# A change to a kernel

A Trainium2 kernel in raw Bass. Each change is traced through the code before it is run; then its result is given, and at the end why.

## The inputs

From the reference program:

~~~python
kernel_name = 'mk_lm_tower_d2_tok_ids512_r4_8be05c'
~~~

The reference program's inputs, by name, type and shape:

~~~text
x: int32 [4, 512]
L0_tok_W_emb: float32 [128, 50257]
L0_tok_W_pos: float32 [512, 128]
L0_attn_edge_index: int32 [2, 8192]
L0_attn_edge_attr: float32 [8192, 3]
L0_attn_q_w: float32 [128, 128]
L0_attn_q_b: float32 [128]
L0_attn_k_w: float32 [128, 128]
L0_attn_k_b: float32 [128]
L0_attn_v_w: float32 [128, 128]
L0_attn_v_b: float32 [128]
L0_attn_o_w: float32 [128, 128]
L0_attn_o_b: float32 [128]
L0_attn_eb_w: float32 [8, 3]
L0_attn_eb_b: float32 [8]
L0_ffn_Wg: float32 [128, 16]
L0_ffn_bg: float32 [16]
L0_ffn_We: float32 [16, 128, 128]
L0_ffn_be: float32 [16, 128]
L1_attn_W_in: float32 [128, 512]
L1_attn_conv_w: float32 [256, 4]
L1_attn_conv_b: float32 [256]
L1_attn_W_xproj: float32 [256, 40]
L1_attn_W_dt: float32 [8, 256]
L1_attn_b_dt: float32 [256]
L1_attn_A_log: float32 [256, 16]
L1_attn_D: float32 [256]
L1_attn_W_out: float32 [256, 128]
L1_attn_gamma: float32 [128]
L1_attn_beta: float32 [128]
L1_ffn_gate_w: float32 [128, 16]
L1_ffn_w1: float32 [16, 128, 512]
L1_ffn_b1: float32 [16, 512]
L1_ffn_w2: float32 [16, 512, 128]
L1_ffn_b2: float32 [16, 128]
L1_ffn_sw1: float32 [128, 512]
L1_ffn_sb1: float32 [512]
L1_ffn_sw2: float32 [512, 128]
L1_ffn_sb2: float32 [128]
~~~

## The kernel

This version passes the check below. Parts that the changes do not touch are left out, as marked.

~~~python
from contextlib import ExitStack
import numpy as np
import concourse.bass as bass
from concourse import mybir
F32 = mybir.dt.float32
BF16 = mybir.dt.bfloat16
F16 = mybir.dt.float16
I32 = mybir.dt.int32
U32 = mybir.dt.uint32
ACT = mybir.ActivationFunctionType
ALU = mybir.AluOpType
AX = mybir.AxisListType
P = 128
B, N, D = 4, 512, 128
T = B * N
NT = T // P
TB = N // P
H, HD = 8, 16
G = 4
NG = H // G
EDGES = 8192
EPS = 1e-5
EXPERTS0 = 16
DI, DS, DR, DC = 256, 16, 8, 4
NH = DI // P
E1, HID = 16, 512
CAP = T // E1
HC = HID // P
FAR = 1024.0
Q_PART = (0, 0, 0, 1, 1, 2)
K_PART = (0, 1, 2, 0, 1, 0)
NTERM = len(Q_PART)
Q_RUNS = ((0, 3, 0, 0), (3, 2, 1, 0), (5, 1, 2, 0))
K_RUNS = ((0, 3, 0, 1), (3, 2, 0, 1), (5, 1, 0, 0))
STACK_LOADS = len(Q_RUNS) + len(K_RUNS)
ROW_CB = NTERM * HD
ROW_MAX = ROW_CB + 3
ROWS_A, ROWS_B = ROW_MAX, ROW_MAX + 3
UNITS = B * H
QKV_BANK = (0, 3, 2, 5)
LAG = 7
SPAN = 1024
NSPAN = T // SPAN
SU = 4
ROUTE = D + E1
BITS = 30
STEPS = BITS // 2
LAST_NORMS = [("own", 0), ("own", 1), ("own", 2), ("next", 0), ("own", 3), ("next", 1), ("next", 2), ("next", 3)]
AHEAD = 5
A1, B1 = 16, 8
def slots():
# ... lines 52 to 55 left out
        def score(t, u=u, now=now):
            if u < UNITS:
                now.append(("score", u, t))
        def when(first, step, kind, count, v=v, now=now):
            if v >= first and (v - first) % step == 0 and (v - first) // step < count:
                now.append((kind, (v - first) // step, 0))
        score(0)
        if 0 <= v - G < UNITS:
            now.append(("pv", (v - G) // G, (v - G) % G))
        score(1)
        if u % G == 0 and 0 < u <= UNITS:
            now.append(("turn_max", u // G - 1, 0))
        if 0 <= v < UNITS:
            now.append(("prob", v, 0))
        score(2)
        if 0 <= v < UNITS:
            now.append(("prob", v, 1))
        score(3)
        if u < 2:
            now.append(("qkv", u + 2, 0))
        if 2 <= u < 4:
            now.append(("parts", u, 0))
        when(2 * G, G, "turn_out", UNITS // G)
        when(H + G + 2, H, "turn_back", B)
        when(H + G + 3, H, "project", B)
        when(H + G + 4, H, "normalise", B)
        when(H + G + 6, H, "norm", B)
        out.append(now)
    last = [["gate 0"], [], [], [], ["pick 0"], [], [],
            ["select 0", "select 1", "update 0", "update 1"],
            ["renorm 0", "expand 0", "renorm 1"], [], [],
            ["conv 0 0", "gate 1", "expand 1", "conv 0 1", "smooth 0", "pick 1", "conv 1 0", "select 2", "select 3",
             "update 2", "update 3", "reduce 0", "renorm 2", "renorm 3", "relu 0", "conv 1 1", "expand 2", "smooth 1",
             "expand 3", "conv 2 0", "reduce 1", "conv 2 1", "smooth 2", "relu 1", "conv 3 0", "reduce 2",
             "conv 3 1", "smooth 3", "relu 2"]]
    for now, more in zip(out[UNITS + LAG - 1:], last):
        for piece in more:
            kind, k, *half = piece.split()
            now.append((kind, int(k), int(half[0]) if half else 0))
    return out
SLOTS = slots()
X_BANK = (7, 7, 6, 7)
DT_BANK = (6, 5, 6, 0, 4, 5, 6, 7)
BANK_USES = ("turn_max", "turn_out", "turn_back", "project", "norm")
NORMED = {piece: k for k, piece in enumerate((p for now in SLOTS for p in now if p[0] in ("normalise", "renorm")),
                                             B + 1)}
BANK_USE = {piece: k for k, piece in enumerate(p for now in SLOTS for p in now if p[0] in BANK_USES)}
def tower_kernel(nc, ids, emb, pos, edges, wanted, absent, attrs, ebw, ident, identb, ones,
                 wq, wk, wv, wo, qb, kb, vb, ob,
                 lane, wg0, bg0, we0, be0,
                 w_in, conv_w, conv_b, w_x, c_pick, w_dt, b_dt, a_log, d_skip, w_out, gamma, beta,
                 gate_w, w1, b1, w2, b2, sw1, sb1, sw2, sb2,
                 same_expert, bit_values, before, onesb, run_start, a_iota, b_iota, tile_of, own_expert, own_a,
                 out):
    ctx = ExitStack()
    with ctx:
        def sb(name, shape, dt=F32, stack=ctx):
            return stack.enter_context(nc.sbuf_tensor(name, shape, dt))
        def sem(name):
            return ctx.enter_context(nc.semaphore(name))
        def dram(name, shape, dt=F32):
            return nc.dram_tensor(name, shape, dt, kind="Internal").ap()
        h = sb("h", [P, NT, D])
        xn = sb("xn", [P, NT, D])
        xT = sb("xT", [P, T])
        stats = sb("stats", [P, NT, 6])
        mv = sb("mv", [P, NT, 2])
        rstd = sb("rstd", [P, NT])
# ... lines 124 to 139 left out
        bdt_sb = sb("bdt_sb", [P, NH])
        a_sb = sb("a_sb", [P, NH, DS])
        ds_sb = sb("ds_sb", [P, NH])
        wout_sb = sb("wout_sb", [P, NH, D])
        gamma_sb = sb("gamma_sb", [P, D])
        beta_sb = sb("beta_sb", [P, D])
        ps = ctx.enter_context(nc.psum_tensor("ps", [P, 8, 512], F32))
# ... lines 147 to 201 left out
        sz = sb("sz", [P, NH, T], F32, mam)
        xc = sb("xc", [P, NH, T], F32, mam)
        dt = sb("dt", [P, NH, T], F32, mam)
        dtx = sb("dtx", [P, NH, T], F32, mam)
        dbl_mem = sb("dbl_mem", [P, 2, SPAN], F32, mam)
        dbl = dbl_mem[0:32].rearrange("p k n -> p (k n)")
        c_stack = sb("c_stack", [P, T], BF16, mam)
        c_mid = sb("c_mid", [P, B, N], BF16, mam)
        a_neg = sb("a_neg", [P, NH, DS], F32, mam)
        d_diag = sb("d_diag", [P, NH, P], F32, mam)
        decay = sb("decay", [P, 4, SPAN], F32, mam)
        drive = sb("drive", [P, 4, SPAN], F32, mam)
        state = sb("state", [P, 2, SPAN], F32, mam)
        read_out = sb("read_out", [P, 4, SPAN], F32, mam)
        conv = [a.rearrange("p k (j n) -> p k j n", n=N) for a in (read_out[:, 0:2], state[:])]
        b_mem = sb("b_mem", [P, 2, SPAN], F32, mam)
        b_row = (b_mem[:, 0, :], b_mem[:, 1, :], dbl_mem[:, 0, :], dbl_mem[:, 1, :])
        mam.close()
# ... lines 220 to 310 left out
        pads_set, xz_full, xi_done, z_done = sem("pads_set"), sem("xz_full"), sem("xi_done"), sem("z_done")
        conv_done, xc_done = sem("conv_done"), sem("xc_done")
        beta_added = sem("beta_added")
        c_rest_done, c_mid_done = sem("c_rest_done"), sem("c_mid_done")
        late_mid_done, late_c_done = sem("late_mid_done"), sem("late_c_done")
        dbl_full, dbl_done, c_cast, c_done = (
            sem(n) for n in ("dbl_full", "dbl_done", "c_cast", "c_done"))
        b_out = sem("b_out")
        dt_full, dt_abs, dt_relu, dt_log, dt_done, dtx_done = (
            sem(n) for n in ("dt_full", "dt_abs", "dt_relu", "dt_log", "dt_done", "dtx_done"))
        diag_done, edge_zero = sem("diag_done"), sem("edge_zero")
        row_b_in = [sem(f"row_b_in{j}") for j in range(SU)]
# ... lines 323 to 345 left out
        def tile_cols(i):
            return slice(i * P, (i + 1) * P)
# ... lines 348 to 361 left out
        def _(sp):
# ... lines 363 to 393 left out
            for g in range(UNITS // G):
# ... lines 395 to 398 left out
                if g == 1:
                    for dst, src in ((win_sb, w_in), (cw_sb, conv_w), (cvb_sb, conv_b), (wx_sb, w_x),
                                     (pick_sb, c_pick), (wdt_sb, w_dt), (bdt_sb, b_dt), (a_sb, a_log),
                                     (ds_sb, d_skip), (wout_sb, w_out), (gamma_sb, gamma), (beta_sb, beta)):
                        sp.dma_start(dst[:], src).then_inc(mamba_in, 16)
            def row_of(q, i, j):
                sp.wait_ge(drive_full, i * (NH * SU) + (q * NH * DS + NH * (j + 1)))
                sp.dma_start(b_row[j],
                             b_d[bass.ds(i * SU + j, 1), q * SPAN:(q + 1) * SPAN].partition_broadcast(P)
                             ).then_inc(row_b_in[j], 16)
            for b in range(B):
# ... lines 410 to 442 left out
        def _(pool):
# ... lines 444 to 447 left out
            def gather_tokens(b):
                for i in range(b * TB, (b + 1) * TB):
                    pool.indirect_dma_start(h[:, i, :], None, emb,
                                            bass.IndirectOffsetOnAxis(ids_sb[:, i:i + 1], 0)).then_inc(emb_in[b], 16)
# ... lines 452 to 502 left out
            for b in range(2):
                cols, rest, mid = slice(b * N, (b + 1) * N), c_rest[:, b, :], c_mid[:, b, :]
                pool.wait_ge(c_rest_done, b + 1)
                if not b:
                    pool.wait_ge(beta_added, 1)
# ... lines 508 to 515 left out
            for q in range(NSPAN):
# ... lines 517 to 523 left out
                with pool.Fori(0, DS // SU) as i:
                    for j in range(SU):
                        pool.wait_ge(row_b_in[j], i * 16 + (q * DS // SU + 1) * 16)
                        for half in range(NH):
                            n = NH * j + half
                            pool.wait_ge(dtx_done, NH * q + half + 1)
                            pool.wait_ge(scanned, i * (NH * SU) + (q * NH * DS + n + 1))
                            nc.gpsimd.tensor_tensor(drive[:, n % 4, :], dtx[:, half, q * SPAN:(q + 1) * SPAN],
                                                    b_row[j], ALU.mult).then_inc(drive_full, 1)
            for norm, b in LAST_NORMS:
# ... lines 534 to 544 left out
            def gather_rows(e):
                if e % B1 == 0:
                    pool.wait_ge(idx_done, e // B1 + 1)
                if e >= AHEAD:
                    pool.wait_ge(rows_turned, e - AHEAD + 1)
                pool.indirect_dma_start(rows[:, e, :], None, route_d,
                                        bass.IndirectOffsetOnAxis(idx_t[:, e:e + 1], 0)).then_inc(rows_in[e % AHEAD], 16)
            def add_rows(e):
                k = e // 2
                pool.wait_ge(routed_done, e + 1)
                if k:
                    pool.wait_ge(added[e % 2], 16 * k)
                elif e:
                    pool.wait_ge(zeroed, 17)
                else:
                    pool.wait_ge(base_out, 16)
                pool.indirect_dma_start((out, odd_d)[e % 2], bass.IndirectOffsetOnAxis(idx_t[:, e:e + 1], 0),
                                        routed[:, e, :], None, compute_op=ALU.add).then_inc(added[e % 2], 16)
# ... lines 563 to 571 left out
        def _(act):
            steps = [0]
            def link(ins):
                steps[0] += 1
                ins.then_inc(act_step, 1)
                act.wait_ge(act_step, steps[0])
            act.wait_ge(proj_in, 128)
            link(nc.scalar.mul(qb4[:], qb_sb[:], 1.0 / HD ** 0.5))
            def xT_copy(b):
                act.wait_ge(turned, b + 1)
                nc.scalar.copy(xT[:, b * N:(b + 1) * N], ps[:, 6 + b % 2, :]).then_inc(xT_done, 1)
            def qk_parts(b):
                act.wait_ge(qkv_full, b + 1)
                if b >= 2:
                    act.wait_ge(parts_done, b - 1)
                nc.scalar.activation(qk[:, b % 2, 0, :], ps[:, QKV_BANK[b], :], ACT.Identity, bias=qb4[:],
                                     scale=1.0 / HD ** 0.5)
                link(nc.scalar.activation(qk[:, b % 2, 1, :], ps[:, QKV_BANK[b] + 1, :], ACT.Identity,
                                          bias=kb_sb[:]))
                if b >= 2:
                    act.wait_ge(parts_out[b - 2], 16)
                nc.scalar.copy(qk_part[:, b % 2, :, 0, :], qk[:, b % 2]).then_inc(part_cast, 1)
                act.wait_ge(part_rest, b + 1)
                nc.scalar.copy(qk_part[:, b % 2, :, 1, :], qk_rest[:]).then_inc(part_cast, 1)
            xT_copy(0)
            xT_copy(1)
            qk_parts(0)
            qk_parts(1)
            xT_copy(2)
            xT_copy(3)
            act.wait_ge(cb_turned, 1)
            nc.scalar.copy(cb_row[:], ps[0:3 * H * TB, 7, 0:P // 2].bitcast(BF16)).then_inc(cb_rows, 1)
            def silus(b):
                act.wait_ge(xz_full, 2 * b + 1)
                for half in range(NH):
                    ins = nc.scalar.copy(xi[:, half, b, DC - 1:], ps[:, 2 + half, :])
                ins.then_inc(xi_done, 1)
                act.wait_ge(xz_full, 2 * b + 2)
                for half in range(NH):
                    ins = nc.scalar.activation(sz[:, half, b * N:(b + 1) * N], ps[:, 2 + NH + half, :], ACT.Silu)
                ins.then_inc(z_done, 1)
            def conv_silu(b):
                for half in range(NH):
                    act.wait_ge(conv_done, NH * b + half + 1)
                    nc.scalar.activation(xc[:, half, b * N:(b + 1) * N], conv[b % 2][:, half, 1, :], ACT.Silu,
                                         bias=cvb_sb[:, half:half + 1]).then_inc(xc_done, 1)
            def projected(b):
                act.wait_ge(dbl_full, b + 1)
                nc.scalar.copy(dbl[:, b * N:(b + 1) * N], ps[0:32, X_BANK[b], :]).then_inc(dbl_done, 1)
                nc.scalar.copy(c_stack[:, b * N:(b + 1) * N], ps[:, X_BANK[b], :]).then_inc(c_cast, 1)
            def dt_abs_of(b):
                for half in range(NH):
                    k = NH * b + half
                    act.wait_ge(dt_full, k + 1)
                    nc.scalar.activation(dt[:, half, b * N:(b + 1) * N], ps[:, DT_BANK[k], :], ACT.Abs,
                                         bias=bdt_sb[:, half:half + 1]).then_inc(dt_abs, 1)
            for now in SLOTS:
                for piece in now:
                    kind, k, j = piece
                    if kind in ("turn_max", "turn_back", "norm"):
                        act.wait_ge(bank_full, BANK_USE[piece] + 1)
                    if kind == "qkv":
                        qk_parts(k)
                    if kind == "turn_max":
                        if k >= 2:
                            act.wait_ge(max_in[k % 2], 16 * (k // 2))
                        nc.scalar.copy(nmax_row[:, k % 2, :],
                                       ps[0:3 * G * TB, 7, 0:P // 2].bitcast(BF16)).then_inc(bank_read, 1)
                    if kind == "prob":
                        g, hh = k // G, k % G
                        if hh == 0 and j == 0 and g >= 2:
                            act.wait_ge(pv_full, g - 1)
                        act.wait_ge(expo_full, 2 * k + j + 1)
                        nc.scalar.activation(probs[:, g % 2, hh, 2 * j:2 * j + 2, :],
                                             ps[:, 2 + 2 * j:4 + 2 * j, :], ACT.Exp).then_inc(expo_read, 1)
                    if kind == "pv" and j == G - 1:
                        act.wait_ge(pv_full, k + 1)
                        nc.scalar.copy(oT[:, k % 2, :], ps[:, 6, :]).then_inc(pv_read, 1)
                    if kind == "turn_back":
                        nc.scalar.copy(onT[:], ps[:, 7, :]).then_inc(bank_read, 1)
                    if kind == "norm":
                        nc.scalar.activation(xT[:, k * N:(k + 1) * N], ps[:, 7, :], ACT.Copy,
                                             accum_out=pooled[:, k:k + 1]).then_inc(bank_read, 1)
                    if kind == "gate":
                        act.wait_ge(gate_full, 2 * k + 2)
                        nc.scalar.activation(small[:, 32:48], small[:, 16:32], ACT.Exp, bias=small[:, 80:81],
                                             accum_out=small[:, 81:82]).then_inc(gate_exp, 1)
                    if kind == "renorm":
                        act.wait_ge(turned3, k + 1)
                        nc.scalar.copy(xT[:, k * N:(k + 1) * N], ps[:, k % 2, :]).then_inc(xT3_done, 1)
                    if kind == "expand":
                        silus(k)
                    if kind == "smooth":
                        conv_silu(k)
                    if kind == "reduce":
                        projected(k)
                        dt_abs_of(k)
            def log_of(q):
                act.wait_ge(dt_abs, NH * 2 * (q + 1))
                for half in range(NH):
                    d_ = dt[:, half, q * SPAN:(q + 1) * SPAN]
                    ins = nc.scalar.activation(d_, d_, ACT.Exp, scale=-1.0)
                if q == 0:
                    link(nc.scalar.activation(a_neg[:], a_sb[:], ACT.Exp))
                    link(nc.scalar.mul(a_neg[:], a_neg[:], -1.0))
                else:
                    link(ins)
                for half in range(NH):
                    d_ = dt[:, half, q * SPAN:(q + 1) * SPAN]
                    nc.scalar.activation(d_, d_, ACT.Ln, bias=1.0).then_inc(dt_log, 1)
            def decay_of(q, i, n):
                j, half = n // NH, n % NH
                act.wait_ge(dt_done, NH * q + half + 1)
                act.wait_ge(scanned, i * (NH * SU) + (q * NH * DS + n + 1))
                nc.scalar.activation(
                    decay[:, n % 4, :].rearrange("p (b n) -> p b n", n=N)[:, :, 1:],
                    dt[:, half, q * SPAN:(q + 1) * SPAN].rearrange("p (b n) -> p b n", n=N)[:, :, 1:],
                    ACT.Exp, scale=a_neg[:, half, bass.ds(i * SU + j, 1)]).then_inc(decay_full, 1)
            log_of(0)
            projected(3)
            act.wait_ge(edge_zero, 1)
            dt_abs_of(3)
            for n in range(NH * SU):
                decay_of(0, 0, n)
            log_of(1)
            for b in range(2, B):
                act.wait_ge(c_rest_done, b + 1)
                nc.scalar.copy(c_stack[64:96, b * N:(b + 1) * N], c_rest[64:96, b, :]).then_inc(late_mid_done, 1)
                nc.scalar.copy(c_mid[96:128, b, :], c_rest[96:128, b, :]).then_inc(late_mid_done, 1)
            with act.Fori(1, DS // SU) as i:
                for n in range(NH * SU):
                    decay_of(0, i, n)
            act.wait_ge(late_c_done, B - 2)
            for dst, src in ((gw_sb, gate_w), (same_sb, same_expert), (bits_sb, bit_values),
                             (before_sb, before), (onesb_sb, onesb), (start_sb, run_start), (ai_sb, a_iota),
                             (bi_sb, b_iota), (tile_sb, tile_of), (own_sb, own_expert), (own_a_sb, own_a), (sw1_sb, sw1),
                             (sw2_sb, sw2), (sb1_sb, sb1), (sb2_sb, sb2), (b1_sb, b1), (b2_sb, b2)):
                act.dma_start(dst[:], src).then_inc(moe_in, 16)
            with act.Fori(0, DS // SU) as i:
                for n in range(NH * SU):
                    decay_of(1, i, n)
            def xT_of(b):
                act.wait_ge(turned4, b + 1)
                nc.scalar.copy(xT[:, b * N:(b + 1) * N], ps[:, b, :]).then_inc(xT4_done, 1)
            for k, (norm, b) in enumerate(LAST_NORMS):
                if norm == "next" and b:
                    xT_of(b - 1)
                act.wait_ge(ln_shift, k + 1)
                for i in range(b * TB, (b + 1) * TB):
                    ins = nc.scalar.activation(xn[:, i, :], (xn if norm == "own" else h)[:, i, :], ACT.Identity,
                                               bias=shift[:, i:i + 1], scale=rstd[:, i:i + 1])
                ins.then_inc(ln_done, 1)
            xT_of(B - 1)
            act.wait_ge(shifted, 1)
            nc.scalar.activation(prob[:], logit[:], ACT.Exp).then_inc(exped, 1)
            act.sem_inc(shid_done, HC)
            act.wait_ge(moe_in, 16 * 17)
            act.sem_inc(shared_done, 1)
            with act.Fori(0, B) as i:
                for c in range(HC):
                    act.wait_ge(shid_full, i * HC + (c + 1))
                    act.wait_ge(sy_full, i + 1)
                    nc.scalar.activation(shid[:, c, :], ps[:, c, :], ACT.Gelu_apprx_tanh,
                                         bias=sb1_sb[:, c:c + 1]).then_inc(shid_done, 1)
                act.wait_ge(sy_full, i + 2)
                nc.scalar.activation(shared[:, bass.ds(i * N, N)], ps[:, 7, :], ACT.Copy).then_inc(shared_done, 1)
            act.wait_ge(hot_done, 1)
            nc.scalar.activation(val_b[:].rearrange("p e i k b -> p (e i) k b")[:, :, 0, :], hot_b[:], ACT.Copy,
                                 scale=lane_sb[:]).then_inc(val_done, 1)
            def rows_turn(e):
                act.wait_ge(rows_turned, e + 1)
                if e >= 2:
                    act.wait_ge(eh_full, e - 1)
                nc.scalar.copy(rowsT[:, e % 2, :], ps[:, 4 * (e % 2), 0:P]).then_inc(rowsT_done, 1)
# ... lines 746 to 755 left out
        def _(dve):
            steps = [0]
            norms = [0]
            def link(ins):
                steps[0] += 1
                ins.then_inc(dve_step, 1)
                dve.wait_ge(dve_step, steps[0])
            def norm_stats(b, src):
                for i in range(b * TB, (b + 1) * TB):
                    ins = nc.vector.bn_stats(stats[:, i, :], src[:, i, :])
                link(ins)
                for i in range(b * TB, (b + 1) * TB):
                    ins = nc.vector.bn_aggr(mv[:, i, :], stats[:, i, :])
                ins.then_inc(ln_mv, 1)
            def normalise(b, src):
                norms[0] += 1
                dve.wait_ge(ln_rstd, norms[0])
                for i in range(b * TB, (b + 1) * TB):
                    ins = nc.vector.tensor_scalar(xn[:, i, :], src[:, i, :], mv[:, i, 0:1], rstd[:, i:i + 1],
                                                  ALU.subtract, ALU.mult)
                ins.then_inc(ln_done, 1)
# ... lines 777 to 785 left out
            def embed(b):
                dve.wait_ge(emb_in[b], 16 * TB)
                link(nc.vector.tensor_tensor(h[:, b * TB:(b + 1) * TB, :], h[:, b * TB:(b + 1) * TB, :],
                                             pos_sb[:], ALU.add))
                norm_stats(b, h)
# ... lines 791 to 851 left out
            def pick(g):
                dve.wait_ge(gate_rows, g + 1)
                dve.wait_ge(lane_in, 16)
                link(nc.vector.tensor_copy(pick_b[:, g, :], ps[:, 6 * g, 32:36]))
                nc.vector.tensor_scalar(off_w[:, 2 * g:2 * g + 2], pick_b[:, g, 0:2], float(D), lane_sb[:], ALU.mult,
                                        ALU.add)
                nc.vector.tensor_copy(off_b[:, 2 * g:2 * g + 2], pick_b[:, g, 0:2]).then_inc(gate_off, 1)
            def gate_of(b):
                return pick_b[:, b // 2, 2 + b % 2:3 + b % 2]
            def update(b):
                hb = h[:, b * TB:(b + 1) * TB, :]
                dve.wait_ge(bias_in[b], 16)
                link(nc.vector.tensor_scalar(b_sel[:, 1, b, :], b_sel[:, 0, b, :], gate_of(b), None, ALU.mult))
                link(nc.vector.tensor_tensor(hb, hb, b_sel[:, 1, b:b + 1, :].to_broadcast([P, TB, D]), ALU.add))
                dve.wait_ge(y0_full, b + 1)
                link(nc.vector.tensor_tensor(hb, hb, ps[:, b % 2, :].rearrange("p (t d) -> p t d", t=TB), ALU.add))
                norm_stats(b, h)
            def convolve(b, halves):
                dve.wait_ge(xi_done, b + 1)
                for half in halves:
                    if b >= 2:
                        dve.wait_ge(xc_done, NH * (b - 2) + half + 1)
                    c0, c1 = conv[b % 2][:, half, 0, :], conv[b % 2][:, half, 1, :]
                    link(nc.vector.tensor_scalar(c0, xi[:, half, b, 0:N], cw_sb[:, half, 0:1], None, ALU.mult))
                    link(nc.vector.scalar_tensor_tensor(c1, xi[:, half, b, 1:1 + N], cw_sb[:, half, 1:2], c0,
                                                        ALU.mult, ALU.add))
                    link(nc.vector.scalar_tensor_tensor(c0, xi[:, half, b, 2:2 + N], cw_sb[:, half, 2:3], c1,
                                                        ALU.mult, ALU.add))
                    nc.vector.scalar_tensor_tensor(c1, xi[:, half, b, 3:3 + N], cw_sb[:, half, 3:4], c0,
                                                   ALU.mult, ALU.add).then_inc(conv_done, 1)
            def c_left_over(b):
                cols = slice(b * N, (b + 1) * N)
                dve.wait_ge(c_cast, b + 1)
                nc.vector.tensor_tensor(c_rest[:, b, :], ps[:, X_BANK[b], :], c_stack[:, cols],
                                        ALU.subtract).then_inc(c_rest_done, 1)
            def dt_relu_of(b):
                for half in range(NH):
                    k = NH * b + half
                    dve.wait_ge(dt_abs, k + 1)
                    nc.vector.tensor_scalar(dtx[:, half, b * N:(b + 1) * N], ps[:, DT_BANK[k], :],
                                            bdt_sb[:, half:half + 1], 0.0, ALU.add, ALU.max).then_inc(dt_relu, 1)
            for now in SLOTS:
                for piece in now:
                    kind, k, j = piece
                    if kind == "parts":
                        qkv_parts(k)
                    if kind == "score":
                        g, hh, n = k // G, k % G, TB * k + j
                        dve.wait_ge(scores_full, n + 1)
                        nc.vector.tensor_reduce(nmax[:, g % 2, hh * TB + j:hh * TB + j + 1], ps[:, n % 2, :],
                                                AX.X, ALU.max, negate=True).then_inc(scores_read, 1)
                        if hh == G - 1 and j == TB - 1:
                            dve.wait_ge(scores_read, TB * (k + 1))
                            m = nmax[:, g % 2]
                            link(nc.vector.tensor_copy(nmax_part[:, g % 2, 0], m))
                            link(nc.vector.tensor_tensor(nmax_rest[:], m, nmax_part[:, g % 2, 0], ALU.subtract))
                            link(nc.vector.tensor_copy(nmax_part[:, g % 2, 1], nmax_rest[:]))
                            nc.vector.tensor_tensor(nmax_part[:, g % 2, 2], nmax_rest[:], nmax_part[:, g % 2, 1],
                                                    ALU.subtract).then_inc(max_parts, 1)
                            dve.wait_ge(max_parts, g + 1)
                    if kind in ("turn_out", "project"):
                        dve.wait_ge(bank_full, BANK_USE[piece] + 1)
                    if kind == "turn_out":
                        g = k % NG
                        o = ps[:, 7, :].rearrange("p (t g e) -> p t g e", t=TB, g=G)
                        link(nc.vector.reciprocal(r_den[:], o[:, :, :, HD]))
                        nc.vector.tensor_tensor(
                            o_nat[:, :, g * G:(g + 1) * G, :], o[:, :, :, 0:HD],
                            r_den[:].rearrange("p t (g o) -> p t g o", o=1).to_broadcast([P, TB, G, HD]),
                            ALU.mult).then_inc(bank_read, 1)
                    if kind == "project":
                        hb = h[:, k * TB:(k + 1) * TB, :]
                        nc.vector.tensor_tensor(hb, hb, ps[:, 7, :].rearrange("p (t d) -> p t d", t=TB),
                                                ALU.add).then_inc(bank_read, 1)
                        dve.wait_ge(bank_read, BANK_USE[piece] + 1)
                        norm_stats(k, h)
                    if kind in ("normalise", "renorm"):
                        normalise(k, h)
                    if kind == "gate":
                        gate(k)
                    if kind == "pick":
                        pick(k)
                    if kind == "select":
                        dve.wait_ge(emb_in[k], 16 * (TB + 1))
                        nc.vector.tensor_scalar(w_sel[:, 1, k, :], w_sel[:, 0, k, :], gate_of(k), None,
                                                ALU.mult).then_inc(sel_done, 1)
                    if kind == "update":
                        update(k)
                    if kind == "conv":
                        if k == j == 0:
                            dve.wait_ge(mamba_in, 16 * 12)
                            dve.wait_ge(pads_set, 1)
                            for half in range(NH):
                                ins = nc.vector.tensor_scalar(d_diag[:, half, :], id_f[:], ds_sb[:, half:half + 1],
                                                              None, ALU.mult)
                            ins.then_inc(diag_done, 1)
                        convolve(k, (j,))
                    if kind == "relu":
                        c_left_over(k)
                        dt_relu_of(k)
            def dt_of(q, half):
                dve.wait_ge(dt_relu, NH * 2 * q + NH + half + 1)
                dve.wait_ge(xc_done, NH * 2 * q + NH + half + 1)
                dve.wait_ge(dt_log, NH * q + half + 1)
                d_, x_ = dt[:, half, q * SPAN:(q + 1) * SPAN], dtx[:, half, q * SPAN:(q + 1) * SPAN]
                nc.vector.tensor_tensor(d_, d_, x_, ALU.add).then_inc(dt_done, 1)
                dve.wait_ge(dt_done, NH * q + half + 1)
                nc.vector.tensor_tensor(x_, d_, xc[:, half, q * SPAN:(q + 1) * SPAN], ALU.mult).then_inc(dtx_done, 1)
            dve.sem_inc(scanned, 4)
            dve.sem_inc(read_full, NH)
            dt_of(0, 0)
            dt_of(0, 1)
            c_left_over(3)
            dt_relu_of(3)
            for q in range(NSPAN):
                with dve.Fori(0, DS // SU) as i:
                    for j in range(SU):
                        for half in range(NH):
                            n = NH * j + half
                            unit = q * NH * DS + n
                            dve.wait_ge(decay_full, i * (NH * SU) + (unit + 1))
                            dve.wait_ge(drive_full, i * (NH * SU) + (unit + 1 + NH * SU))
                            dve.wait_ge(read_full, i * (NH * SU) + (unit + 1))
                            nc.vector.tensor_tensor_scan(state[:, half, :], decay[:, n % 4, :], drive[:, n % 4, :],
                                                         0.0, ALU.mult, ALU.add).then_inc(scanned, 1)
                        dve.wait_ge(c_full, i * SU + (q * (DS + 1) + j + 1))
                        for half in range(NH):
                            unit = q * NH * DS + NH * j + half
                            dve.wait_ge(scanned, i * (NH * SU) + (unit + 5))
                            dve.wait_ge(y_added, i * (NH * SU) + (unit + 1))
                            nc.vector.tensor_tensor(read_out[:, (NH * j + half) % 4, :].rearrange("p (b n) -> p b n", n=N),
                                                    state[:, half, :].rearrange("p (b n) -> p b n", n=N),
                                                    ps[:, 4 + 2 * (j % 2):6 + 2 * (j % 2), :], ALU.mult
                                                    ).then_inc(read_full, 1)
                if q == 0:
                    dt_of(1, 0)
                dve.wait_ge(y_full, q + 1)
                for half in range(NH):
                    s_ = sz[:, half, q * SPAN:(q + 1) * SPAN].rearrange("p (b n) -> p b n", n=N)
                    nc.vector.tensor_tensor(s_, ps[:, 2 * half:2 * half + 2, :], s_, ALU.mult).then_inc(y_done, 1)
                if q == 0:
                    dt_of(1, 1)
            for norm, b in LAST_NORMS:
                xb, hb = xn[:, b * TB:(b + 1) * TB, :], h[:, b * TB:(b + 1) * TB, :]
                if norm == "own":
                    dve.wait_ge(out1_full, b + 1)
                    nc.vector.tensor_tensor(xb, xb, ps[:, 4 + b, :].rearrange("p (t d) -> p t d", t=TB),
                                            ALU.add).then_inc(out1_read, 1)
                    dve.wait_ge(out1_read, b + 1)
                    norm_stats(b, xn)
                else:
                    dve.wait_ge(ln_done, 3 * B + LAST_NORMS.index(("own", b)) + 1)
                    link(nc.vector.tensor_tensor(xb, xb, gamma_sb[:].rearrange("p (o d) -> p o d", o=1)
# ... lines 1005 to 1011 left out
            def over_e(a):
                return a.rearrange("p (i o) -> p i o", o=1).to_broadcast([P, NT, E1])
# ... lines 1014 to 1025 left out
                def bits(step, k0, k1):
                    return bits_sb[:, bass.ds(i * 4 + step, 1), k0:k1].rearrange("p o k -> p (o k)")
# ... lines 1028 to 1052 left out
            def over_i(a):
                return a.rearrange("p (e o) -> p e o", o=1).to_broadcast([P, E1, NT])
            def flat(a):
                return a.rearrange("p e i -> p (e i)")
            link(nc.vector.tensor_tensor(over[:], pe_t, over_i(thr_n[:]), ALU.is_gt))
            link(nc.vector.tensor_tensor(even[:], pe_t, over_i(thr_n[:]), ALU.is_equal))
            def runs(mask, k):
                link(nc.vector.tensor_tensor_scan(flat(run[:, k]), start_sb[:], flat(mask), 0.0, ALU.mult, ALU.add))
# ... lines 1061 to 1110 left out
            def expert_bias(e):
                dve.wait_ge(eh_full, e + 1)
                if e >= 2:
                    dve.wait_ge(eh_done, e - 1)
                nc.vector.tensor_tensor(pre[:, e % 2], ps[:, 1 + e % 2, :].rearrange("p (c n) -> p c n", c=HC),
                                        b1_sb[:, e, :].rearrange("p (c o) -> p c o", o=1).to_broadcast([P, HC, P]),
                                        ALU.add).then_inc(pre_done, 1)
# ... lines 1118 to 1125 left out
        def _(pe):
            mm, tr = nc.tensor.matmul, nc.tensor.transpose
            pe.wait_ge(const_in, 32)
            def turn(b):
                pe.wait_ge(ln_done, b + 1)
                if b >= 2:
                    pe.wait_ge(xT_done, b - 1)
                for i in range(TB):
                    ins = tr(ps[:, 6 + b % 2, tile_cols(i)], xn[:, b * TB + i, :], id_f[:])
                ins.then_inc(turned, 1)
# ... lines 1136 to 1164 left out
            pe.wait_ge(part_cast, 1)
            def project_x(b):
                pe.wait_ge(xc_done, NH * (b + 1))
                for half in range(NH):
                    ins = mm(ps[:, X_BANK[b], :], wx_sb[:, half, :], xc[:, half, b * N:(b + 1) * N],
                             start=(half == 0), stop=(half == NH - 1))
                ins.then_inc(dbl_full, 1)
            def project_dt(b):
                pe.wait_ge(dbl_done, b + 1)
                for half in range(NH):
                    k = NH * b + half
                    if DT_BANK[k] == X_BANK[b]:
                        pe.wait_ge(c_cast, b + 1)
                        pe.wait_ge(c_rest_done, b + 1)
                    mm(ps[:, DT_BANK[k], :], wdt_sb[:, tile_cols(half)], dbl[0:DR, b * N:(b + 1) * N],
                       start=True, stop=True).then_inc(dt_full, 1)
            for now in SLOTS:
                for piece in now:
# ... lines 1183 to 1214 left out
                    if kind == "pv":
                        b, g = k // NG, k % NG
                        pe.wait_ge(expo_read, 2 * G * (k + 1) - (1 if j < 2 else 0))
                        if k and j == 0:
                            pe.wait_ge(pv_read, k)
# ... lines 1220 to 1255 left out
                        pe.wait_ge(sel_done, k + 1)
                        if k >= 2:
                            pe.wait_ge(xT3_done, k - 1)
                        for t in range(TB):
                            ins = mm(ps[:, k % 2, tile_cols(t)], xT[:, k * N + t * P:k * N + (t + 1) * P],
                                     w_sel[:, 1, k, :], start=True, stop=True)
                        ins.then_inc(y0_full, 1)
                    if kind == "renorm":
                        pe.wait_ge(ln_done, NORMED[piece])
                        for t in range(TB):
                            ins = tr(ps[:, k % 2, tile_cols(t)], xn[:, k * TB + t, :], id_f[:])
                        ins.then_inc(turned3, 1)
                    if kind == "expand":
                        pe.wait_ge(xT3_done, k + 1)
                        if k == 0:
                            pe.wait_ge(mamba_in, 16 * 12)
                            pe.wait_ge(expo_read, 2 * UNITS)
                        for n in range(4):
                            if k:
                                pe.wait_ge(xi_done if n < 2 else z_done, k)
                            if k == 2 and n == 3:
                                pe.wait_ge(dt_abs, NH)
                                pe.wait_ge(dt_relu, NH)
                            ins = mm(ps[:, 2 + n, :], win_sb[:, tile_cols(n)], xT[:, k * N:(k + 1) * N], start=True,
                                     stop=True)
                            if n % 2:
                                ins.then_inc(xz_full, 1)
                    if kind == "reduce":
                        if k == 0:
                            pe.wait_ge(bank_read, len(BANK_USE))
                            pe.wait_ge(gate_off, 2)
                            pe.wait_ge(z_done, 2)
                        else:
                            pe.wait_ge(dt_abs, NH * k)
                            pe.wait_ge(dt_relu, NH * k)
                        if k == 1:
                            pe.wait_ge(xT3_done, B)
                        if k == 2:
                            pe.wait_ge(z_done, B)
                        project_x(k)
                        project_dt(k)
            pe.wait_ge(dt_abs, NH * 3 - NH)
            pe.wait_ge(dt_relu, NH * 3 - NH)
            project_x(3)
            pe.wait_ge(c_rest_done, 3)
            project_dt(3)
            pe.wait_ge(diag_done, 1)
            pe.sem_inc(y_added, 4)
            def spread_c(q, state, bank):
                for b in range(2):
                    ins = mm(ps[:, bank + b, :], pick_sb[:, state, :].rearrange("p o m -> p (o m)"),
                             c_stack[:, q * SPAN + b * N:q * SPAN + (b + 1) * N], start=True, stop=True)
                ins.then_inc(c_full, 1)
            def start_y(q):
                for half in range(NH):
                    if q:
                        pe.wait_ge(y_done, NH * (q - 1) + half + 1)
                    for b in range(2):
                        mm(ps[:, 2 * half + b, :], d_diag[:, half, :],
                           xc[:, half, q * SPAN + b * N:q * SPAN + (b + 1) * N], start=True, stop=True)
            for q in range(NSPAN):
                if q == 0:
                    start_y(0)
                    pe.wait_ge(c_done, 4)
                    pe.wait_ge(dt_abs, NH * B)
                    pe.wait_ge(dt_relu, NH * B)
                    pe.wait_ge(read_full, NH)
                    spread_c(0, slice(0, 1), 4)
                else:
                    pe.wait_ge(read_full, NH * q * DS)
                    pe.wait_ge(late_c_done, B - 2)
                    pe.wait_ge(late_mid_done, 2 * (B - 2))
                    spread_c(q, slice(0, 1), 4)
                    start_y(q)
                with pe.Fori(0, DS // SU) as i:
                    for j in range(SU):
                        pe.wait_ge(read_full, i * (NH * SU) + NH * (q * DS + j + 1))
                        spread_c(q, bass.ds(i * SU + (j + 1), 1), 4 + 2 * ((j + 1) % 2))
                        for half in range(NH):
# ... lines 1335 to 1372 left out
            def sum_and_shared(i, step, search=True, last=False):
# ... lines 1374 to 1379 left out
                for k in range(2 * (step % 2), 2 * (step % 2) + 2):
                    if step < 2:
                        pe.wait_ge(shid_done, i * HC + (k + 1))
                        mm(ps[:, k, :], sw1_sb[:, tile_cols(k)], xT[:, bass.ds(i * N, N)], start=True,
                           stop=True).then_inc(shid_full, 1)
                    else:
                        if k == 0:
                            pe.wait_ge(shid_done, i * HC + 2 * HC)
# ... lines 1388 to 1424 left out
            def expert_in(e):
                pe.wait_ge(rows_in[e % AHEAD], 16 * (e // AHEAD + 1))
                if e >= 2:
                    pe.wait_ge(rowsT_done, e - 1)
                tr(ps[:, 4 * (e % 2), 0:P], rows[:, e, 0:D], id_f[:]).then_inc(rows_turned, 1)
            def expert_hidden(e):
                pe.wait_ge(rowsT_done, e + 1)
                if e >= 2:
                    pe.wait_ge(pre_done, e - 1)
                for c in range(HC):
                    ins = mm(ps[:, 1 + e % 2, tile_cols(c)], w1_sb[:, e, tile_cols(c)], rowsT[:, e % 2, :],
                             start=True, stop=True)
                ins.then_inc(eh_full, 1)
            def expert_out(e):
                pe.wait_ge(eh_done, e + 1)
                if e >= 2:
                    pe.wait_ge(routed_done, e - 1)
                o = ps[:, 3 + 2 * (e % 2), 0:P]
                mm(o, ones_f[0:1, :], b2_sb[:, e, :], start=True, stop=False)
                for c in range(HC):
                    ins = mm(o, hid[:, e % 2, c, :], w2_sb[:, e, c, :], start=False, stop=(c == HC - 1))
                ins.then_inc(ey_full, 1)
# ... lines 1447 to 1455 left out
def _layout(x, L0_tok_W_emb, L0_tok_W_pos, L0_attn_edge_index, L0_attn_edge_attr, L0_attn_q_w, L0_attn_q_b,
# ... lines 1457 to 1464 left out
    wanted[:, 0:TB] = np.arange(P)[:, None] + P * np.arange(TB)
    bf16 = mybir.dt.np(BF16)
    def halves(a):
        return c(a.reshape((NH, P) + a.shape[1:]).swapaxes(0, 1))
# ... lines 1469 to 1514 left out
def kernel(**inputs):
    import concourse.bacc as bacc
    from concourse.bass_utils import run_bass_kernel_spmd
    arrays = _layout(**{k: np.asarray(v) for k, v in inputs.items()})
    nc = bacc.Bacc("TRN2", target_bir_lowering=False, num_devices=1)
    args = [nc.dram_tensor(name, a.shape, mybir.dt.from_np(a.dtype), kind="ExternalInput").ap()
            for name, a in arrays.items()]
    out = nc.dram_tensor("out", (T, D), F32, kind="ExternalOutput").ap()
    tower_kernel(nc, **dict(zip(arrays, args)), out=out)
    r = run_bass_kernel_spmd(nc, [arrays], core_ids=[0])
    return r.results[0]["out"].reshape(B, N, D)
~~~

## The check

Each version is built for the chip and then run in the instruction-level simulator with its race detector on. The run must end, and the outputs must be finite and agree with the reference within bounds. A version can fail by a data race, a semaphore race, a deadlock, NaN or inf, wrong values, a read of memory that it has not written, or a refusal by the build. The simulator fills memory that was never written with NaN and refuses most reads of bytes that still belong to an earlier tile.

## Change 1, to the kernel above

~~~diff
--- before.py
+++ after.py
@@ -86,8 +86,8 @@
             ["renorm 0", "expand 0", "renorm 1"], [], [],
             ["conv 0 0", "gate 1", "expand 1", "conv 0 1", "smooth 0", "pick 1", "conv 1 0", "select 2", "select 3",
              "update 2", "update 3", "reduce 0", "renorm 2", "renorm 3", "relu 0", "conv 1 1", "expand 2", "smooth 1",
-             "expand 3", "conv 2 0", "reduce 1", "conv 2 1", "smooth 2", "relu 1", "conv 3 0", "reduce 2",
-             "conv 3 1", "smooth 3", "relu 2"]]
+             "expand 3", "conv 2 0", "reduce 1", "conv 2 1", "smooth 2", "relu 1", "conv 3 0", "conv 3 1",
+             "log 0", "smooth 3", "reduce 2", "dtx 0", "reduce 3", "relu 2", "relu 3"]]
     for now, more in zip(out[UNITS + LAG - 1:], last):
         for piece in more:
             kind, k, *half = piece.split()
@@ -625,6 +625,19 @@
                     act.wait_ge(dt_full, k + 1)
                     nc.scalar.activation(dt[:, half, b * N:(b + 1) * N], ps[:, DT_BANK[k], :], ACT.Abs,
                                          bias=bdt_sb[:, half:half + 1]).then_inc(dt_abs, 1)
+            def log_of(q):
+                act.wait_ge(dt_abs, NH * 2 * (q + 1))
+                for half in range(NH):
+                    d_ = dt[:, half, q * SPAN:(q + 1) * SPAN]
+                    ins = nc.scalar.activation(d_, d_, ACT.Exp, scale=-1.0)
+                if q == 0:
+                    link(nc.scalar.activation(a_neg[:], a_sb[:], ACT.Exp))
+                    link(nc.scalar.mul(a_neg[:], a_neg[:], -1.0))
+                else:
+                    link(ins)
+                for half in range(NH):
+                    d_ = dt[:, half, q * SPAN:(q + 1) * SPAN]
+                    nc.scalar.activation(d_, d_, ACT.Ln, bias=1.0).then_inc(dt_log, 1)
             for now in SLOTS:
                 for piece in now:
                     kind, k, j = piece
@@ -666,19 +679,8 @@
                     if kind == "reduce":
                         projected(k)
                         dt_abs_of(k)
-            def log_of(q):
-                act.wait_ge(dt_abs, NH * 2 * (q + 1))
-                for half in range(NH):
-                    d_ = dt[:, half, q * SPAN:(q + 1) * SPAN]
-                    ins = nc.scalar.activation(d_, d_, ACT.Exp, scale=-1.0)
-                if q == 0:
-                    link(nc.scalar.activation(a_neg[:], a_sb[:], ACT.Exp))
-                    link(nc.scalar.mul(a_neg[:], a_neg[:], -1.0))
-                else:
-                    link(ins)
-                for half in range(NH):
-                    d_ = dt[:, half, q * SPAN:(q + 1) * SPAN]
-                    nc.scalar.activation(d_, d_, ACT.Ln, bias=1.0).then_inc(dt_log, 1)
+                    if kind == "log":
+                        log_of(0)
             def decay_of(q, i, n):
                 j, half = n // NH, n % NH
                 act.wait_ge(dt_done, NH * q + half + 1)
@@ -687,10 +689,7 @@
                     decay[:, n % 4, :].rearrange("p (b n) -> p b n", n=N)[:, :, 1:],
                     dt[:, half, q * SPAN:(q + 1) * SPAN].rearrange("p (b n) -> p b n", n=N)[:, :, 1:],
                     ACT.Exp, scale=a_neg[:, half, bass.ds(i * SU + j, 1)]).then_inc(decay_full, 1)
-            log_of(0)
-            projected(3)
             act.wait_ge(edge_zero, 1)
-            dt_abs_of(3)
             for n in range(NH * SU):
                 decay_of(0, 0, n)
             log_of(1)
@@ -890,6 +889,14 @@
                     dve.wait_ge(dt_abs, k + 1)
                     nc.vector.tensor_scalar(dtx[:, half, b * N:(b + 1) * N], ps[:, DT_BANK[k], :],
                                             bdt_sb[:, half:half + 1], 0.0, ALU.add, ALU.max).then_inc(dt_relu, 1)
+            def dt_of(q, half):
+                dve.wait_ge(dt_relu, NH * 2 * q + NH + half + 1)
+                dve.wait_ge(xc_done, NH * 2 * q + NH + half + 1)
+                dve.wait_ge(dt_log, NH * q + half + 1)
+                d_, x_ = dt[:, half, q * SPAN:(q + 1) * SPAN], dtx[:, half, q * SPAN:(q + 1) * SPAN]
+                nc.vector.tensor_tensor(d_, d_, x_, ALU.add).then_inc(dt_done, 1)
+                dve.wait_ge(dt_done, NH * q + half + 1)
+                nc.vector.tensor_tensor(x_, d_, xc[:, half, q * SPAN:(q + 1) * SPAN], ALU.mult).then_inc(dtx_done, 1)
             for now in SLOTS:
                 for piece in now:
                     kind, k, j = piece
@@ -946,23 +953,15 @@
                                                               None, ALU.mult)
                             ins.then_inc(diag_done, 1)
                         convolve(k, (j,))
+                    if kind == "dtx":
+                        dt_of(0, 0)
+                        dt_of(0, 1)
                     if kind == "relu":
                         c_left_over(k)
                         dt_relu_of(k)
-            def dt_of(q, half):
-                dve.wait_ge(dt_relu, NH * 2 * q + NH + half + 1)
-                dve.wait_ge(xc_done, NH * 2 * q + NH + half + 1)
-                dve.wait_ge(dt_log, NH * q + half + 1)
-                d_, x_ = dt[:, half, q * SPAN:(q + 1) * SPAN], dtx[:, half, q * SPAN:(q + 1) * SPAN]
-                nc.vector.tensor_tensor(d_, d_, x_, ALU.add).then_inc(dt_done, 1)
-                dve.wait_ge(dt_done, NH * q + half + 1)
-                nc.vector.tensor_tensor(x_, d_, xc[:, half, q * SPAN:(q + 1) * SPAN], ALU.mult).then_inc(dtx_done, 1)
+            dve.wait_ge(dt_relu, NH * B)
             dve.sem_inc(scanned, 4)
             dve.sem_inc(read_full, NH)
-            dt_of(0, 0)
-            dt_of(0, 1)
-            c_left_over(3)
-            dt_relu_of(3)
             for q in range(NSPAN):
                 with dve.Fori(0, DS // SU) as i:
                     for j in range(SU):
@@ -1286,19 +1285,16 @@
                             pe.wait_ge(gate_off, 2)
                             pe.wait_ge(z_done, 2)
                         else:
-                            pe.wait_ge(dt_abs, NH * k)
-                            pe.wait_ge(dt_relu, NH * k)
+                            pe.wait_ge(dt_abs, NH * min(k, 2))
+                            pe.wait_ge(dt_relu, NH * min(k, 2))
                         if k == 1:
                             pe.wait_ge(xT3_done, B)
                         if k == 2:
                             pe.wait_ge(z_done, B)
                         project_x(k)
+                        if k == 3:
+                            pe.wait_ge(c_rest_done, 3)
                         project_dt(k)
-            pe.wait_ge(dt_abs, NH * 3 - NH)
-            pe.wait_ge(dt_relu, NH * 3 - NH)
-            project_x(3)
-            pe.wait_ge(c_rest_done, 3)
-            project_dt(3)
             pe.wait_ge(diag_done, 1)
             pe.sem_inc(y_added, 4)
             def spread_c(q, state, bank):
~~~

### Trace

1. The hunks in order.
- `last` in `slots()`: the final list puts "conv 3 1" straight after "conv 3 0", then "log 0", "smooth 3", "reduce 2", "dtx 0", "reduce 3", "relu 2", "relu 3".
- ACT: `log_of` is defined before the slot loop (`dt`, `a_neg`, `dt_abs`, `dt_log`). A "log" branch is added; the post-loop `log_of(0)`, `projected(3)` and `dt_abs_of(3)` go, and `edge_zero` is now waited for after them.
- DVE: `dt_of` moves up (`dt`, `dtx`, `xc`, `dt_done`, `dtx_done`), with a "dtx" branch. `dve.wait_ge(dt_relu, NH * B)` is new before the two `sem_inc`s; the post-loop `dt_of(0, …)`, `c_left_over(3)` and `dt_relu_of(3)` go.
- PE: "reduce" also handles k=3, with `min(k, 2)` and a `c_rest_done` wait; the post-loop copy goes (banks 6 and 7).

2. Orders in the last slot.
- ACT: …, expand 3, reduce 1, smooth 2, log 0, smooth 3, reduce 2, reduce 3.
- DVE: …, conv 2 0, conv 2 1, relu 1, conv 3 0, conv 3 1, dtx 0, relu 2, relu 3.
- PE: …, expand 3, reduce 1, reduce 2, reduce 3.
"log" and "dtx" are in neither `BANK_USES` nor the `NORMED` filter, so those counts stay.

3. Can `log_of(0)` be reached and met? It waits for `dt_abs` ≥ 4. `dt_abs_of(0)` and `dt_abs_of(1)` give exactly 4, both earlier on ACT. The in-place Exp covers columns 0..1023, whose last writers are those four Abs instructions. The link after the `a_neg` instructions comes behind both Exps in ACT's strict FIFO, and the Ln instructions follow that wait.

4. Is `a_neg` now written too early over attention memory, and is `a_sb` loaded? smooth 2 on ACT needed `conv_done` 6, and DVE passed `mamba_in` ≥ 192 before its first conv, so `a_sb` has landed. `dt_abs` 4 implies PE's reduce 1, which waited for `xT3_done` ≥ 4, after all the pv, project and update work. The exact overlay lies in left-out allocations, but the known attention readers are behind this point.

5. `dt_of(0, half)` on DVE. For half 0: `dt_relu` ≥ 3, `xc_done` ≥ 3, `dt_log` ≥ 1; for half 1: 4, 4, 2. relu 1 brings `dt_relu` to 4, smooth 1 brings `xc_done` to 4, and log 0 brings `dt_log` to 2. Reads and writes stay in columns 0..1023, with `dt_done` waited for between the add and the multiply. ACT next touches `dt` at columns 1024 and up in `dt_abs_of(2)`, so there is no overlap. Afterwards relu 2 writes `dtx` 1024..1535, which is separate.

6. Convs. conv 3 0 waits for `xi_done` ≥ 4 and `xc_done` ≥ 3; conv 3 1 waits for `xc_done` ≥ 4. Both come from expand 3 and smooth 1, earlier on ACT. smooth 3 waits for `conv_done` 7 and 8, and DVE issues those without needing log 0. No cycle arises there.

7. PE reduce 2. It waits for `dt_abs` ≥ 4, `dt_relu` ≥ 4 and `z_done` ≥ 4. `project_x(2)` needs `xc_done` ≥ 6 and writes bank 6, whose former content (DT index 2) was read under those waits. `project_dt(2)` waits for `dbl_done` ≥ 3 and writes banks 4 and 5. Expand's readers of those are behind `z_done` 4, and DT index 1 (bank 5) is behind `dt_relu` 4.

8. PE reduce 3. `min(3, 2)` gives 4 and 4, the number the removed code had (`NH * 3 - NH` = 4). `project_x(3)` waits for `xc_done` ≥ 8 and writes bank 7. Its previous content is `X_BANK[1]`, read by ACT's `projected(1)` before `dt_abs` 3 and by DVE's `c_left_over(1)` before `dt_relu` 3. Both are covered.
Bank 6 for DT index 6 holds `X_BANK[2]`. Its readers are two ACT copies, behind `dbl_done` ≥ 4, and `c_left_over(2)`, behind `c_rest_done` ≥ 3. Bank 7 for DT index 7 equals `X_BANK[3]`, so `c_cast` ≥ 4 and `c_rest_done` ≥ 4 are waited for. No bank collision is open.

9. Does that form a cycle? PE's index 7 needs `c_left_over(3)`, which on DVE follows relu 2. relu 2 needs `dt_abs` 5 and 6, from `dt_abs_of(2)`, fed by PE's `project_dt(2)`, already issued. `c_left_over(3)` needs `c_cast` 4, from ACT's `projected(3)`, fed by `project_x(3)`, also issued before. dtx 0 stands ahead of relu 2 and needs only log 0. ACT's `dt_abs_of(3)` then takes DT index 6, then 7, after `projected(3)` has released both copies. The chain drains.

10. The new DVE wait. `dt_relu` ≥ 8: relu 0 to relu 3 give 8, all issued before it. ACT's decays need `scanned` ≥ 1, which now comes after that, but reduce 3 stands before them on ACT, so nothing loops. PE's `read_full` ≥ 2 before `spread_c(0, …)` is likewise only later. Pool's drives also wait on `scanned`, so `drive` starts no earlier than the final relu. This adds order and removes none.

11. The removed and moved waits. `edge_zero` used to precede `dt_abs_of(3)` and now follows it; could something need it there? `dt_abs_of(3)` reads PSUM and writes `dt` and never touches `decay`. The first `decay` write is still after `act.wait_ge(edge_zero, 1)`, and a scan needs `decay_full`. The Pool write behind `edge_zero` is in left-out lines and is not guessed at.

12. Aliases. `conv[1]` is `state`, and smooth 3 reads it on ACT. The first scan writes it only after `decay_full` 1, issued behind smooth 3 on FIFO ACT. `b_row[2]` and `b_row[3]` share `dbl_mem` with `dbl`, which PE reads in `project_dt(3)`. Their loads go through `drive_full`, whose opening increments are left out, as are SP's other waits. Could the new timing expose them? PE's `project_dt(3)` and its operands keep their predecessors, and drives start later. Of the drive's waits only `dtx_done` comes earlier, and the printed drive also needs `scanned`.

13. PE after the loop. `start_y(0)` writes banks 0 to 3. Bank 0 (DT index 3) is behind `dt_abs`/`dt_relu` 4, bank 1 behind `xT3_done` 4, banks 2 and 3 behind `z_done` 4. `spread_c(0, …, 4)` waits for `dt_abs` ≥ 8 and `dt_relu` ≥ 8, so DT banks 4 and 5 have been read. `log_of(1)` waits for `dt_abs` ≥ 8, and `dt_of(1, …)` for `dt_relu` 7 and 8; all are reached. Late casts keep their `c_rest_done` waits.

14. Weighing. Every traced wait is met by an earlier issued producer, and each reused bank is closed. The riskiest new access is PE's reduce 3 writing banks 6 and 7 inside the loop, closed by `pe.wait_ge(c_rest_done, 3)`, `dbl_done` ≥ 4 and the `c_cast`/`c_rest_done` waits in `project_dt`. The remaining doubt is in left-out Pool and SP lines around `edge_zero` and the row loads. The forecast is a pass.

Verdict before the run: it passes the check (chance of passing: 87 in 100).

### Result

The version passed the check.

## Why change 1 passed

A near version deadlocked:

~~~text
DeadlockException: Deadlock detected!
simulate(): machine quiescent with 20 timeline(s) still parked — deadlock:
  core 0 I-1096: parked on SemWait { wait: SyncWait { sync_type: semaphore, id: 189, ant_name: Some("dt_full"), wait_mode: sem_ge_imm, wait_value: Some(8), wait_reg: None }, receive_overhead_ns: 8 }
  core 0 I-154: parked on SemWait { wait: SyncWait { sync_type: semaphore, id: 189, ant_name: Some("dt_full"), wait_mode: sem_ge_imm, wait_value: Some(8), wait_reg: None }, receive_overhead_ns: 0 }
[cut]
~~~

From that version to this one:

~~~diff
--- before.py
+++ after.py
@@ -87,6 +87,6 @@
             ["conv 0 0", "gate 1", "expand 1", "conv 0 1", "smooth 0", "pick 1", "conv 1 0", "select 2", "select 3",
              "update 2", "update 3", "reduce 0", "renorm 2", "renorm 3", "relu 0", "conv 1 1", "expand 2", "smooth 1",
-             "expand 3", "conv 2 0", "reduce 1", "conv 2 1", "smooth 2", "relu 1", "conv 3 0", "reduce 2",
-             "conv 3 1", "smooth 3", "relu 2", "reduce 3", "log 0", "dtx 0", "relu 3"]]
+             "expand 3", "conv 2 0", "reduce 1", "conv 2 1", "smooth 2", "relu 1", "conv 3 0", "conv 3 1",
+             "log 0", "smooth 3", "reduce 2", "dtx 0", "reduce 3", "relu 2", "relu 3"]]
     for now, more in zip(out[UNITS + LAG - 1:], last):
         for piece in more:
~~~

The riskiest point is the place of "log 0" relative to "reduce 3" on ACT. In `project_dt(3)` the second half has `DT_BANK[7]` equal to `X_BANK[3]` (both 7), so PE waits for `c_rest_done` ≥ 4. That increment comes only from `c_left_over(3)` in DVE's "relu 3", behind "dtx 0", whose `dt_of(0, 0)` waits for `dt_log` ≥ 1 from `log_of(0)`.

The near version's ACT order was "reduce 3", then "log 0". `dt_abs_of(3)` parked on `dt_full` ≥ 8. PE's eighth increment needed `c_rest_done` 4, DVE stood in "dtx 0" on `dt_log` 1, and ACT's `log_of(0)` stood behind the parked wait: a closed cycle. The message names one edge, `dt_full` with `wait_value: Some(8)`; the code supplies the others, and the excerpt does not say which engine each parked instruction is on.

Here `"log 0", "smooth 3", "reduce 2", "dtx 0", "reduce 3"` puts `log_of(0)` first. It needs only `dt_abs` ≥ 4, from reduces 0 and 1. DVE then gets past "dtx 0" to "relu 3", and PE posts `dt_full` 8. The deciding rule is from the code: each engine runs its own waits in list order, so the waits across the lists must form no cycle.

The trace in hindsight. The forecast was right. Step 9 decided it: it followed PE's index 7 to `c_left_over(3)`, back through "dtx 0" to "log 0", and noted that dtx 0 "needs only log 0"; step 3 shows that `log_of(0)` needs only `dt_abs` 4. Step 9 does not spell out that "log 0" must precede "reduce 3" on ACT, but step 2 lists that order. Steps 4, 11 and 12 lean on left-out lines: the attention overlay, the Pool write behind `edge_zero`, and SP's row loads with the opening `drive_full` increments. The pass settles those doubts for the simulator's check only; nothing was run on a chip.

To carry over. When a phase is moved into lists that several engines replay in order, follow each bank-reuse wait (here `c_rest_done` for bank 7) to its producer, and check that nothing ahead of that producer on its engine waits, directly or through a third engine, for something that comes only after the consumer's own wait.
